# Layernorm, then causal rotary attention plus binary-weight feed-forward, added residually

A Trainium2 kernel in Tile, and a series of changes to it. Each change is traced through the code, then its result is given.

The kernel walks 128 head slots (16 batches of 8 heads) and two more that drain: slot g scores head g, finishes attention for head g-1 and projects head g-2, while feed-forward matmuls fill the gaps on PE. Projections and feed-forward tiles accumulate in PSUM tag `mm`, scores in `s`, transposes and attention outputs in `t`, and the output sums of a batch in `y0` and `y1`. ScalarE does the exponentials, ReLUs and some evacuations, VectorE the reductions and the other evacuations, GpSimd the softmax scaling and part of the rotary arithmetic. PE runs in written order throughout, VectorE only in the preamble; elsewhere data dependencies, slot releases and the edges that `behind` adds limit the order.

## The reference

~~~python
import numpy as np
import jax
import jax.numpy as jnp
def _softmax(x, axis=-1):
    return jax.nn.softmax(x, axis=axis)
def _gelu(x):
    return jax.nn.gelu(x, approximate=True)
def _silu(x):
    return jax.nn.silu(x)
def _sigmoid(x):
    return jax.nn.sigmoid(x)
def _layernorm(x, axis=-1, eps=1e-05):
    m = jnp.mean(x, axis=axis, keepdims=True)
    v = jnp.var(x, axis=axis, keepdims=True)
    return (x - m) / jnp.sqrt(v + eps)
def _scatter_add(tgt, idx, src, axis=0):
    return tgt.at[idx].add(src)
def _segment_sum(src, seg, n):
    return jax.ops.segment_sum(src, seg, n)
kernel_name = 'mk_prb_d1_jaxref_r4_ea4e85'
def setup_inputs(seed: int=0):
    np.random.seed(seed)
    _w = jnp.asarray
    def _L0_attn_setup():
        import jax, jax.numpy as jnp
        import numpy as np
        INFTY_APPROX = 1e+30
        ROTARY_BASE = 10000.0
        D_HEAD = 128
        def rope(x, base=ROTARY_BASE):
            *_, length, width = x.shape
            half = width // 2
            positions = jnp.arange(length)[:, None].astype(jnp.float32)
            ang_freqs = jnp.power(base, -jnp.arange(half) / half)[None, :]
            radians = positions * ang_freqs
            cos = jnp.cos(radians).astype(x.dtype)[None, None]
            sin = jnp.sin(radians).astype(x.dtype)[None, None]
            even, odd = jnp.split(x, 2, axis=-1)
            return jnp.concatenate([even * cos - odd * sin, even * sin + odd * cos], axis=-1)
        key = jax.random.key(seed)
        ks = jax.random.split(key, 5)
        B, T, M, H, D = (2, 512, 256, 8, D_HEAD)
        x = jax.random.normal(ks[0], (B, T, M), dtype=jnp.float32)
        scale = M ** (-0.5)
        wq = jax.random.normal(ks[1], (M, H, D), dtype=jnp.float32) * scale
        wk = jax.random.normal(ks[2], (M, H, D), dtype=jnp.float32) * scale
        wv = jax.random.normal(ks[3], (M, H, D), dtype=jnp.float32) * scale
        wo = jax.random.normal(ks[4], (H, D, M), dtype=jnp.float32) * scale
        return {'x': x, 'wq': wq, 'wk': wk, 'wv': wv, 'wo': wo}
    _L0_attn_in = _L0_attn_setup()
    def _L0_ffn_setup():
        import jax, jax.numpy as jnp
        import numpy as np
        import math
        D_IN = 256
        FEATURES = (1024, 1024, 256)
        BATCH, SEQ = (8, 512)
        def _conn_dense(kernel_bool, x):
            w = jnp.where(kernel_bool, jnp.float32(1.0), jnp.float32(-1.0))
            return x @ w
        key = jax.random.key(seed)
        kx, kk0, kk1, kk2 = jax.random.split(key, 4)
        x = jax.random.normal(kx, (BATCH, SEQ, D_IN), dtype=jnp.float32)
        k0 = jax.random.randint(kk0, (2 * D_IN, FEATURES[0]), 0, 2).astype(jnp.bool_)
        k1 = jax.random.randint(kk1, (FEATURES[0], FEATURES[1]), 0, 2).astype(jnp.bool_)
        k2 = jax.random.randint(kk2, (FEATURES[1], FEATURES[2]), 0, 2).astype(jnp.bool_)
        s0 = jnp.asarray(1.0 / math.sqrt(2 * D_IN), dtype=jnp.float32)
        s1 = jnp.asarray(1.0 / math.sqrt(FEATURES[0]), dtype=jnp.float32)
        s2 = jnp.asarray(1.0 / math.sqrt(FEATURES[1]), dtype=jnp.float32)
        return {'x': x, 'k0': k0, 'k1': k1, 'k2': k2, 's0': s0, 's1': s1, 's2': s2}
    _L0_ffn_in = _L0_ffn_setup()
    _d = {'L0_attn_x': _L0_attn_in['x'], 'L0_attn_wq': _L0_attn_in['wq'], 'L0_attn_wk': _L0_attn_in['wk'], 'L0_attn_wv': _L0_attn_in['wv'], 'L0_attn_wo': _L0_attn_in['wo'], 'L0_ffn_k0': _L0_ffn_in['k0'], 'L0_ffn_k1': _L0_ffn_in['k1'], 'L0_ffn_k2': _L0_ffn_in['k2'], 'L0_ffn_s0': _L0_ffn_in['s0'], 'L0_ffn_s1': _L0_ffn_in['s1'], 'L0_ffn_s2': _L0_ffn_in['s2']}
    _x0 = _d['L0_attn_x']
    _d['L0_attn_x'] = jax.random.normal(jax.random.fold_in(jax.random.key(seed), 1), (16, 512, 256), dtype=_x0.dtype)
    del _x0
    return _d
def reference(L0_attn_x, L0_attn_wq, L0_attn_wk, L0_attn_wv, L0_attn_wo, L0_ffn_k0, L0_ffn_k1, L0_ffn_k2, L0_ffn_s0, L0_ffn_s1, L0_ffn_s2):
    def _L0_attn_ref(x, wq, wk, wv, wo):
        import jax, jax.numpy as jnp
        import numpy as np
        INFTY_APPROX = 1e+30
        ROTARY_BASE = 10000.0
        D_HEAD = 128
        def rope(x, base=ROTARY_BASE):
            *_, length, width = x.shape
            half = width // 2
            positions = jnp.arange(length)[:, None].astype(jnp.float32)
            ang_freqs = jnp.power(base, -jnp.arange(half) / half)[None, :]
            radians = positions * ang_freqs
            cos = jnp.cos(radians).astype(x.dtype)[None, None]
            sin = jnp.sin(radians).astype(x.dtype)[None, None]
            even, odd = jnp.split(x, 2, axis=-1)
            return jnp.concatenate([even * cos - odd * sin, even * sin + odd * cos], axis=-1)
        B, T, M = x.shape
        q = jnp.einsum('bim,mhd->bhid', x, wq)
        k = jnp.einsum('bim,mhd->bhid', x, wk)
        v = jnp.einsum('bim,mhd->bhid', x, wv)
        q = rope(q)
        k = rope(k)
        s = jnp.einsum('bhid,bhjd->bhij', q, k) / jnp.asarray(D_HEAD, q.dtype)
        i = jnp.arange(T)[:, None]
        j = jnp.arange(T)[None, :]
        mask = (i < j)[None, None]
        s = s - jnp.asarray(INFTY_APPROX, s.dtype) * mask
        p = jax.nn.softmax(s, axis=-1)
        o = jnp.einsum('bhij,bhjd->bhid', p, v)
        return jnp.einsum('bhid,hdm->bim', o, wo)
    def _L0_ffn_ref(x, k0, k1, k2, s0, s1, s2):
        import jax, jax.numpy as jnp
        import numpy as np
        import math
        D_IN = 256
        FEATURES = (1024, 1024, 256)
        BATCH, SEQ = (8, 512)
        def _conn_dense(kernel_bool, x):
            w = jnp.where(kernel_bool, jnp.float32(1.0), jnp.float32(-1.0))
            return x @ w
        h = jnp.concatenate([x, -x], axis=-1)
        h = s0 * _conn_dense(k0, h)
        h = jax.nn.relu(h) * 2
        h = s1 * _conn_dense(k1, h)
        h = jax.nn.relu(h) * 2
        h = s2 * _conn_dense(k2, h)
        return h
    x = L0_attn_x
    xn = _layernorm(x, axis=-1)
    x = x + _L0_attn_ref(xn, L0_attn_wq, L0_attn_wk, L0_attn_wv, L0_attn_wo) + _L0_ffn_ref(xn, L0_ffn_k0, L0_ffn_k1, L0_ffn_k2, L0_ffn_s0, L0_ffn_s1, L0_ffn_s2)
    return x
_drawn_inputs = setup_inputs
def setup_inputs(seed=0):
    import zlib
    import numpy as np
    out = dict(_drawn_inputs(seed))
    spreads = {}
    factors = {'L0_attn_wq': 6.468, 'L0_attn_wk': 6.515}
    for name, (base, spread) in spreads.items():
        noise = np.random.default_rng([zlib.crc32(name.encode()), seed]).standard_normal(out[name].shape)
        drawn = base * np.exp(spread * noise) if base else spread * noise
        out[name] = jnp.asarray(drawn.astype(out[name].dtype))
    for name, factor in factors.items():
        out[name] = (out[name] * factor).astype(out[name].dtype)
    return out
~~~

## The kernel

This version passes the check below.

~~~python
from contextlib import ExitStack
import concourse.bass as bass
import concourse.tile as tile
from concourse import mybir
from concourse.bass import ts
from concourse.masks import make_causal_mask, make_identity
from concourse._compat import with_exitstack
F32 = mybir.dt.float32
F32R = mybir.dt.float32r
U8 = mybir.dt.uint8
AF = mybir.ActivationFunctionType
ALU = mybir.AluOpType
AX = mybir.AxisListType
ROTARY_BASE = 10000.0
INFTY_APPROX = 1e30
LN_EPS = 1e-5
@with_exitstack
def kernel_body(
    ctx: ExitStack,
    tc: tile.TileContext,
    x: bass.AP,
    wq: bass.AP,
    wk: bass.AP,
    wv: bass.AP,
    wo: bass.AP,
    k0: bass.AP,
    k1: bass.AP,
    k2: bass.AP,
    s0: bass.AP,
    s1: bass.AP,
    s2: bass.AP,
    cos_t: bass.AP,
    sin_t: bass.AP,
    out: bass.AP,
):
    nc = tc.nc
    P = 128
    B, T, M = x.shape
    H, D = wq.shape[1], wq.shape[2]
    HD = H * D
    F0, F1 = k0.shape[1], k1.shape[1]
    NT = T // P
    NM = M // P
    NF0, NF1 = F0 // P, F1 // P
    VH = 512 // D
    HALF = D // 2
    N_SLOTS = B * H
    wpool = ctx.enter_context(tc.tile_pool(name="weights", bufs=1))
    cpool = ctx.enter_context(tc.tile_pool(name="consts", bufs=1))
    xpool = ctx.enter_context(tc.tile_pool(name="x", bufs=2))
    npool = ctx.enter_context(tc.tile_pool(name="xn", bufs=1))
    hpool = ctx.enter_context(tc.tile_pool(name="ffn", bufs=1))
    work = ctx.enter_context(tc.tile_pool(name="work", bufs=2))
    small = ctx.enter_context(tc.tile_pool(name="small", bufs=8))
    ps_mm = ctx.enter_context(tc.tile_pool(name="ps_mm", bufs=2, space=bass.MemoryType.PSUM))
    ps_s = ctx.enter_context(tc.tile_pool(name="ps_s", bufs=2, space=bass.MemoryType.PSUM))
    ps_t = ctx.enter_context(tc.tile_pool(name="ps_t", bufs=2, space=bass.MemoryType.PSUM))
    ps_y = ctx.enter_context(tc.tile_pool(name="ps_y", bufs=1, space=bass.MemoryType.PSUM))
    def load_x(b):
        t = xpool.tile([P, NT, M], F32, tag="x", name=f"x_{b}")
        nc.sync.dma_start(t, x[b].rearrange("(c p) m -> p c m", p=P))
        return t
    xs = {0: xpool.tile([P, NT, M], F32, tag="x", name="x_0")}
    for c in range(NT):
        (nc.scalar if c % 2 else nc.sync).dma_start(xs[0][:, c, :], x[0, ts(c, P), :])
    wv_sb = wpool.tile([P, NM, HD], F32, tag="wv", name="wv_sb")
    wq_sb = wpool.tile([P, NM, HD], F32, tag="wq", name="wq_sb")
    wk_sb = wpool.tile([P, NM, HD], F32, tag="wk", name="wk_sb")
    def load_w(engine, sb, w, h0, h1):
        engine.dma_start(
            sb[:, :, h0 * D : h1 * D],
            w[:, h0:h1, :].rearrange("(c p) h d -> p c (h d)", p=P),
        )
    cos_sb = cpool.tile([P, T], F32, tag="cos", name="cos_sb")
    sin_sb = cpool.tile([P, T], F32, tag="sin", name="sin_sb")
    s_sb = cpool.tile([P, 3], F32, tag="s", name="s_sb")
    k0_sb = [
        hpool.tile([P, 2, F0], U8, tag="h1h", name=f"k0_{c}", bufs=2) for c in range(NM)
    ]
    k1_sb = work.tile([P, NF0, F1], U8, tag="v", name="k1_sb")
    k2_sb = hpool.tile([P, NF1, M], U8, tag="h1l", name="k2_sb", bufs=2)
    wo_sb = wpool.tile([P, H, M], F32, tag="wo", name="wo_sb")
    load_w(nc.sync, wq_sb, wq, 0, 2)
    load_w(nc.scalar, wk_sb, wk, 0, 2)
    nc.sync.dma_start(cos_sb, cos_t)
    nc.scalar.dma_start(sin_sb, sin_t)
    for i, s in enumerate((s0, s1, s2)):
        nc.scalar.dma_start(s_sb[:, i : i + 1], s.partition_broadcast(P))
    load_w(nc.sync, wv_sb, wv, 0, VH)
    for c in range(NM):
        nc.sync.dma_start(k0_sb[c], k0.rearrange("(i c p) f -> c p i f", p=P, c=NM)[c])
    load_w(nc.sync, wq_sb, wq, 2, H)
    load_w(nc.sync, wk_sb, wk, 2, H)
    nc.sync.dma_start(k1_sb, k1.rearrange("(c p) f -> p c f", p=P))
    load_w(nc.sync, wv_sb, wv, VH, H)
    nc.sync.dma_start(wo_sb, wo.rearrange("h d m -> d h m"))
    nc.sync.dma_start(k2_sb, k2.rearrange("(c p) f -> p c f", p=P))
    ident = cpool.tile([P, P], F32, tag="ident", name="ident")
    make_identity(nc, ident)
    causal = cpool.tile([P, P], F32, tag="causal", name="causal")
    make_causal_mask(nc, causal, mask_val=-INFTY_APPROX)
    half_sb = cpool.tile([P, NT], F32, tag="half", name="half_sb")
    nc.gpsimd.memset(half_sb, -0.5)
    w0_sb = wpool.tile([P, NM, F0], F32R, tag="w0", name="w0_sb")
    w1_sb = wpool.tile([P, NF0, F1], F32R, tag="w1", name="w1_sb")
    w2_sb = wpool.tile([P, NF1, M], F32R, tag="w2", name="w2_sb")
    sg_sb = cpool.tile([P, 3], F32, tag="sg", name="sg_sb")
    sg2_sb = cpool.tile([P, 3], F32, tag="sg2", name="sg2_sb")
    nsg_sb = cpool.tile([P, 3], F32, tag="nsg", name="nsg_sb")
    ab_sb = cpool.tile([P, 3], F32, tag="ab", name="ab_sb")
    c_sb = cpool.tile([P, 1], F32, tag="c", name="c_sb")
    def make_scales():
        neg = small.tile([P, 3], F32, tag="neg", name="neg", bufs=1)
        nc.vector.tensor_scalar(neg, s_sb, 0.0, None, ALU.is_lt)
        nc.vector.tensor_scalar(sg_sb, s_sb, 0.0, None, ALU.is_gt)
        nc.vector.tensor_tensor(sg_sb, sg_sb, neg, ALU.subtract)
        nc.vector.tensor_scalar(sg2_sb, sg_sb, 2.0, None, ALU.mult)
        nc.vector.tensor_scalar(nsg_sb, sg_sb, -1.0, None, ALU.mult)
        nc.vector.tensor_tensor(ab_sb, s_sb, sg_sb, ALU.mult)
        nc.vector.tensor_scalar(c_sb, ab_sb[:, 0:1], ab_sb[:, 1:2], 8.0, ALU.mult, ALU.mult)
        nc.vector.tensor_tensor(c_sb, c_sb, ab_sb[:, 2:3], ALU.mult)
    def make_w0():
        for c in range(NM):
            kb = hpool.tile([P, F0], F32, tag="h0h", name=f"kb_{c}")
            nc.vector.tensor_scalar(kb, k0_sb[c][:, 1, :], sg_sb[:, 0:1], None, ALU.mult)
            nc.vector.scalar_tensor_tensor(
                w0_sb[:, c, :], k0_sb[c][:, 0, :], sg_sb[:, 0:1], kb, ALU.mult, ALU.subtract
            )
    def make_w1(reduced, raised):
        for c in range(NF0):
            if c % 2:
                behind(nc.scalar.activation(
                    w1_sb[:, c, :], k1_sb[:, c, :], AF.Identity,
                    bias=nsg_sb[:, 1:2], scale=sg2_sb[:, 1:2],
                ), raised)
            else:
                behind(nc.vector.tensor_scalar(
                    w1_sb[:, c, :], k1_sb[:, c, :], sg2_sb[:, 1:2], sg_sb[:, 1:2],
                    ALU.mult, ALU.subtract,
                ), reduced)
    def make_w2(reduced):
        behind(nc.vector.tensor_scalar(
            w2_sb, k2_sb, sg2_sb[:, 2:3], sg_sb[:, 2:3], ALU.mult, ALU.subtract
        ), reduced)
    def behind(instruction, after):
        if after is not None:
            tc.add_manual_dep(instruction.ins, after.ins.name, mybir.DependencyInfo(
                mybir.DependencyClass.NoSync, mybir.DependencyReason.DATA
            ), reason="in its slot")
    xns, xnTs, halves = {}, {}, {}
    def layernorm(b, after=None):
        xt = xs[b]
        st = small.tile([P, NT, nc.vector.BN_STATS_DIM], F32, tag="st", name=f"st_{b}", bufs=2)
        mv = small.tile([P, NT, nc.vector.BN_AGGR_DIM], F32, tag="mv", name=f"mv_{b}", bufs=2)
        for c in range(NT):
            begun = nc.vector.bn_stats(st[:, c, :], xt[:, c, :])
            behind(begun, after)
            nc.vector.bn_aggr(mv[:, c, :], st[:, c, :])
        rs = small.tile([P, NT], F32, tag="rs", name=f"rs_{b}", bufs=2)
        nc.gpsimd.tensor_scalar(rs, mv[:, :, 1], LN_EPS, None, ALU.add)
        raised = nc.gpsimd.tensor_tensor(rs, rs, half_sb, ALU.pow)
        xn = npool.tile([P, NT, M], F32, tag="xn", name=f"xn_{b}")
        for c in range(NT):
            nc.vector.tensor_scalar(
                xn[:, c, :], xt[:, c, :], mv[:, c, 0:1], rs[:, c : c + 1],
                ALU.subtract, ALU.mult,
            )
        xns[b] = xn
        return raised
    def transpose_xn(b):
        xn = xns.pop(b)
        xnT = npool.tile([P, NM, T], F32, tag="xnT", name=f"xnT_{b}")
        xh = npool.tile([P, NM, T], F32R, tag="xh", name=f"xh_{b}")
        xl = npool.tile([P, NM, T], F32R, tag="xl", name=f"xl_{b}")
        xnTs[b], halves[b] = xnT, (xh, xl)
        ready = []
        for m in range(NM):
            pt = ps_t.tile([P, T], F32, tag="t", name=f"pxn_{b}_{m}")
            for c in range(NT):
                nc.tensor.transpose(pt[:, ts(c, P)], xn[:, c, ts(m, P)], ident)
            nc.vector.tensor_copy(xnT[:, m, :], pt)
            if b == 0 and m == NM - 1:
                make_scales()
            ready.append(pt)
            if b or m:
                for n, pt in enumerate(ready, m + 1 - len(ready)):
                    nc.scalar.activation(xh[:, n, :], pt, AF.Identity, scale=c_sb)
                    nc.vector.scalar_tensor_tensor(
                        xl[:, n, :], xnT[:, n, :], c_sb, xh[:, n, :].bitcast(F32),
                        ALU.mult, ALU.subtract,
                    )
                ready.clear()
            yield
    vts, qks, probs, oTs = {}, {}, {}, {}
    def project_v(b, g):
        xnT = xnTs[b]
        vt = work.tile([P, NT, VH * D], F32, tag="v", name=f"v_{b}_{g}")
        vts[b, g] = vt
        for c in range(NT):
            pv = ps_mm.tile([P, T], F32, tag="mm", name=f"pv_{b}_{g}_{c}")
            for m in range(NM):
                nc.tensor.matmul(
                    pv, xnT[:, m, ts(c, P)], wv_sb[:, m, ts(g, VH * D)],
                    start=(m == 0), stop=(m == NM - 1),
                )
            nc.scalar.copy(vt[:, c, :], pv)
            yield
    def project_qk(g):
        b, h = divmod(g, H)
        res = []
        for name, w in (("q", wq_sb), ("k", wk_sb)):
            pq = ps_mm.tile([P, T], F32, tag="mm", name=f"p{name}_{b}_{h}")
            for m in range(NM):
                nc.tensor.matmul(
                    pq, w[:, m, ts(h, D)], xnTs[b][:, m, :],
                    start=(m == 0), stop=(m == NM - 1),
                )
            sw = work.tile([P, T], F32, tag="sw", name=f"sw{name}_{b}_{h}")
            nc.scalar.copy(sw[0:HALF, :], pq[HALF:D, :])
            nc.scalar.copy(sw[HALF:D, :], pq[0:HALF, :])
            rt = work.tile([P, T], F32, tag=f"{name}T", name=f"{name}T_{b}_{h}")
            nc.vector.tensor_tensor(rt, pq, cos_sb, ALU.mult)
            nc.gpsimd.tensor_tensor(sw, sw, sin_sb, ALU.mult)
            nc.gpsimd.tensor_tensor(rt, rt, sw, ALU.add)
            res.append(rt)
        qks[g] = res
    def score_row(g, ic):
        qT, kT = qks[g]
        n = (ic + 1) * P
        ps = ps_s.tile([P, T], F32, tag="s", name=f"s_{g}_{ic}")
        nc.tensor.matmul(ps[:, :n], qT[:, ts(ic, P)], kT[:, :n], start=True, stop=True)
        nc.vector.tensor_tensor(ps[:, ts(ic, P)], ps[:, ts(ic, P)], causal, ALU.add)
        nmax = small.tile([P, 1], F32, tag="nmax", name=f"nmax_{g}_{ic}")
        reduced = nc.vector.tensor_reduce(nmax, ps[:, :n], AX.X, ALU.max, negate=True)
        p = work.tile([P, n], F32, tag=f"p{ic}", name=f"p_{g}_{ic}")
        l = small.tile([P, 1], F32, tag="l", name=f"l_{g}_{ic}")
        raised = nc.scalar.activation(p, ps[:, :n], AF.Exp, bias=nmax, accum_out=l)
        rl = small.tile([P, 1], F32, tag="rl", name=f"rl_{g}_{ic}")
        nc.vector.reciprocal(rl, l)
        nc.gpsimd.tensor_scalar(p, p, rl, 1.0, ALU.mult, ALU.mult)
        probs.setdefault(g, []).append(p)
        return reduced, raised
    def transpose_p(g, jc, pts):
        n = (NT - jc) * P
        pt = ps_t.tile([P, T], F32, tag="t", name=f"pp_{g}_{jc}")
        for ic in range(jc, NT):
            nc.tensor.transpose(pt[:, ts(ic - jc, P)], probs[g][ic][:, ts(jc, P)], ident)
        pT = work.tile([P, n], F32, tag=f"pT{jc}", name=f"pT_{g}_{jc}")
        if jc % 2 == 0:
            nc.vector.tensor_copy(pT, pt[:, :n])
        else:
            nc.scalar.copy(pT, pt[:, :n])
        pts.append(pT)
    def attend(g, pts):
        b, h = divmod(g, H)
        vt = vts[b, h // VH]
        po = ps_t.tile([P, T], F32, tag="t", name=f"po_{g}")
        for jc in range(NT):
            nc.tensor.matmul(
                po[:, jc * P :], vt[:, jc, ts(h % VH, D)], pts[jc],
                start=(jc == 0), stop=(jc == NT - 1),
            )
        oT = work.tile([P, T], F32, tag="oT", name=f"oT_{g}")
        nc.vector.tensor_copy(oT, po)
        oTs[g] = oT
        del probs[g]
    ys, y_done = {}, {}
    N_Y = H + 2 * NF1
    def add_y(b, lhsT, rhs):
        if b not in ys:
            ys[b] = [
                ps_y.tile([P, 2, M], F32, tag=f"y{i}", name=f"y{i}_{b}")
                for i in range(NT // 2)
            ]
            y_done[b] = [0] * NT
        for c in range(NT):
            nc.tensor.matmul(
                ys[b][c // 2][:, c % 2, :], lhsT[:, ts(c, P)], rhs,
                start=(y_done[b][c] == 0 and c % 2 == 0), stop=(y_done[b][c] == N_Y - 1),
                skip_group_check=True,
            )
            y_done[b][c] += 1
            yield
    def project_o(g):
        b, h = divmod(g, H)
        for _ in add_y(b, oTs.pop(g), wo_sb[:, h, :]):
            pass
    def store(b):
        assert y_done[b] == [N_Y] * NT
        xt = xs.pop(b)
        for i in range(NT // 2):
            rows = xt[:, 2 * i : 2 * i + 2, :]
            nc.vector.tensor_tensor(rows, rows, ys[b][i], ALU.add)
            nc.sync.dma_start(
                out[b, 2 * i * P : 2 * (i + 1) * P, :].rearrange("(c p) m -> p c m", p=P),
                rows,
            )
    h0s, h1s = {}, {}
    def ffn0(b, f):
        if f == 0:
            h0s[b] = [
                hpool.tile([P, NF0, T], F32R, tag=f"h0{n}", name=f"h0{n}_{b}") for n in "hl"
            ]
        ph = ps_mm.tile([P, T], F32, tag="mm", name=f"ph0_{b}_{f}")
        for c in range(NM):
            for i in range(2):
                nc.tensor.matmul(
                    ph, w0_sb[:, c, ts(f, P)], halves[b][i][:, c, :],
                    start=(c == 0 and i == 0), stop=(c == NM - 1 and i == 1),
                )
                if c < NM - 1 or i == 0:
                    yield
        hi, lo = h0s[b][0][:, f, :], h0s[b][1][:, f, :]
        nc.scalar.activation(hi, ph, AF.Relu)
        nc.vector.scalar_tensor_tensor(lo, ph, 0.0, hi.bitcast(F32), ALU.max, ALU.subtract)
        yield
    def ffn1(b, f):
        ph = ps_mm.tile([P, T], F32, tag="mm", name=f"ph1_{b}_{f}")
        for c in range(NF0):
            for i in range(2):
                nc.tensor.matmul(
                    ph, w1_sb[:, c, ts(f, P)], h0s[b][i][:, c, :],
                    start=(c == 0 and i == 0), stop=(c == NF0 - 1 and i == 1),
                )
                if c < NF0 - 1 or i == 0:
                    yield
        hi = hpool.tile([P, T], F32R, tag="h1h", name=f"h1h_{b}_{f}", bufs=2)
        lo = hpool.tile([P, T], F32R, tag="h1l", name=f"h1l_{b}_{f}", bufs=2)
        nc.scalar.activation(hi, ph, AF.Relu)
        nc.vector.scalar_tensor_tensor(lo, ph, 0.0, hi.bitcast(F32), ALU.max, ALU.subtract)
        h1s[b, f] = (hi, lo)
        yield
    def ffn2(b, f):
        for r in h1s.pop((b, f)):
            yield from add_y(b, r, w2_sb[:, f, :])
    def some(gen, n):
        for _ in range(n):
            if next(gen, gen) is gen:
                return
    def rest(*gens):
        for gen in gens:
            for _ in gen:
                pass
    def scale_wq(engine, h0, h1, after):
        for c in range(NM):
            cols = wq_sb[:, c, h0 * D : h1 * D]
            if engine is nc.scalar:
                behind(engine.mul(cols, cols, 1.0 / D), after)
            else:
                behind(engine.tensor_scalar(cols, cols, 1.0 / D, None, ALU.mult), after)
    def turn(g, part, pts):
        if 0 <= g < N_SLOTS:
            transpose_p(g, 2 * part, pts)
            transpose_p(g, 2 * part + 1, pts)
    def first_slot():
        l0 = [ffn0(0, f) for f in range(NF0)]
        project_qk(1)
        pv = project_v(0, 0)
        next(pv)
        next(pv)
        for ic in range(NT):
            reduced, raised = score_row(0, ic)
            rest(l0[ic])
            next(pv, None)
        scale_wq(nc.scalar, 2, H, raised)
        rest(*l0[NT:])
        make_w1(reduced, raised)
    def slot_of_head_0(g):
        b = g // H
        pts = []
        if b < B:
            l0 = [ffn0(b, f) for f in range(NF0)]
            project_qk(g + 1)
        else:
            l0 = [iter(())] * NF0
        last = ffn2(b - 1, NF1 - 1)
        for ic in range(NT):
            if b < B:
                score_row(g, ic)
            if ic == 0:
                rest(ffn2(b - 1, NF1 - 2))
            elif ic == 1:
                rest(ffn1(b - 1, NF1 - 1))
            else:
                rest(l0[ic - 2])
        turn(g - 1, 0, pts)
        rest(l0[2])
        project_o(g - 2)
        rest(l0[3])
        turn(g - 1, 1, pts)
        rest(l0[4])
        attend(g - 1, pts)
        rest(l0[5])
        some(last, NT)
        rest(l0[6], last, l0[7])
    def slot_of_head_1(g):
        b = g // H
        pts = []
        if b < B:
            project_qk(g + 1)
            xs_next(b + 1)
            tile = ffn1(b, 0)
        else:
            tile = iter(())
        for ic, n in enumerate((0, 4, 3, 3)):
            if b < B:
                reduced, _ = score_row(g, ic)
            if ic == 0 and g > 1:
                project_o(g - 2)
            some(tile, n)
        if g == 1:
            make_w2(reduced)
        turn(g - 1, 0, pts)
        some(tile, 4)
        turn(g - 1, 1, pts)
        rest(tile)
        if g - 1 < N_SLOTS:
            attend(g - 1, pts)
        if b:
            store(b - 1)
    def slot(g):
        b, h = divmod(g, H)
        pts = []
        if g + 1 < N_SLOTS:
            project_qk(g + 1)
        tile = ffn1(b, h - 1)
        turned = transpose_xn(b + 1) if h == H - 2 and b + 1 < B else iter(())
        for ic in range(NT):
            reduced, _ = score_row(g, ic)
            if ic == 0:
                rest(ffn2(b, h - 2))
            else:
                some(tile, 4)
            if ic % 2 == 0:
                next(turned, None)
        turn(g - 1, 0, pts)
        project_o(g - 2)
        turn(g - 1, 1, pts)
        rest(tile)
        attend(g - 1, pts)
        if h == 2:
            for gv in range(1, HD // (VH * D)):
                rest(project_v(b, gv))
        if b + 1 < B:
            if h == H - 4:
                layernorm(b + 1, reduced)
            if h == H - 1:
                rest(project_v(b + 1, 0))
    def xs_next(b):
        if b < B:
            xs[b] = load_x(b)
    with tc.manual_schedule(engines={mybir.EngineType.PE}):
        with tc.manual_schedule(engines={mybir.EngineType.DVE}):
            scale_wq(nc.gpsimd, 0, 2, layernorm(0))
            rest(transpose_xn(0))
            project_qk(0)
            make_w0()
        first_slot()
        for g in range(1, N_SLOTS + 2):
            (slot_of_head_0, slot_of_head_1, slot)[min(g % H, 2)](g)
_INS = [
    "L0_attn_x", "L0_attn_wq", "L0_attn_wk", "L0_attn_wv", "L0_attn_wo",
    "L0_ffn_k0", "L0_ffn_k1", "L0_ffn_k2", "L0_ffn_s0", "L0_ffn_s1", "L0_ffn_s2",
]
_OUTS = [((16, 512, 256), "float32")]
def _rope_tables(length, width):
    import numpy as np
    half = width // 2
    freqs = np.power(
        np.float32(ROTARY_BASE), -np.arange(half, dtype=np.float32) / np.float32(half)
    ).astype(np.float32)
    radians = freqs[:, None] * np.arange(length, dtype=np.float32)[None, :]
    cos, sin = np.cos(radians), np.sin(radians)
    return (
        np.concatenate([cos, cos]).astype(np.float32),
        np.concatenate([-sin, sin]).astype(np.float32),
    )
def kernel(**inputs):
    import numpy as _np
    import concourse.bacc as _bacc
    import concourse.tile as _tile
    from concourse import mybir as _mybir
    from concourse.bass_utils import run_bass_kernel_spmd as _run
    nc = _bacc.Bacc("TRN2", target_bir_lowering=False, num_devices=1)
    arrays, args = {}, []
    def give(name, a):
        arrays[name] = a
        args.append(nc.dram_tensor(name, a.shape, _mybir.dt.from_np(a.dtype), kind="ExternalInput").ap())
    for name in _INS:
        give(f"in_{name}_dram", _np.ascontiguousarray(inputs[name]))
    length = inputs["L0_attn_x"].shape[1]
    width = inputs["L0_attn_wq"].shape[2]
    for name, a in zip(("cos", "sin"), _rope_tables(length, width)):
        give(f"{name}_dram", a)
    for i, (shape, dtype) in enumerate(_OUTS):
        dt = _mybir.dt.from_np(_np.dtype(dtype))
        args.append(nc.dram_tensor(f"out_{i}_dram", shape, dt, kind="ExternalOutput").ap())
    with _tile.TileContext(nc) as tc:
        kernel_body(tc, *args)
    r = _run(nc, [arrays], core_ids=[0])
    got = tuple(r.results[0][f"out_{i}_dram"] for i in range(len(_OUTS)))
    return got[0]
~~~

## The check

Each version is built for the chip and then run in the instruction-level simulator with its race detector on. The run must end, and the outputs must be finite and agree with the reference within bounds. A version can fail by a data race (a PSUM bank conflict among them), a semaphore race, a deadlock, NaN or inf, wrong values, a read of memory that it has not written, or a refusal by the build. The simulator fills memory that was never written with NaN and refuses most reads of bytes that still belong to an earlier tile. Tile gives a tile its slot at its first write; tiles of one tag take their slots in the order in which the code first writes them, while other ready work may be reordered; a deadlock over slots is found when the kernel is built.

## Change 1, to the kernel above

This one passes the check and is taken as given; some later changes start from it.

~~~diff
--- before.py
+++ after.py
@@ -263,7 +263,6 @@
         oT = work.tile([P, T], F32, tag="oT", name=f"oT_{g}")
         nc.vector.tensor_copy(oT, po)
         oTs[g] = oT
-        del probs[g]
     ys, y_done = {}, {}
     N_Y = H + 2 * NF1
     def add_y(b, lhsT, rhs):
~~~

## Change 2, on top of change 1

~~~diff
--- before.py
+++ after.py
@@ -52,9 +52,9 @@
     hpool = ctx.enter_context(tc.tile_pool(name="ffn", bufs=1))
     work = ctx.enter_context(tc.tile_pool(name="work", bufs=2))
     small = ctx.enter_context(tc.tile_pool(name="small", bufs=8))
-    ps_mm = ctx.enter_context(tc.tile_pool(name="ps_mm", bufs=2, space=bass.MemoryType.PSUM))
+    ps_mm = ctx.enter_context(tc.tile_pool(name="ps_mm", bufs=3, space=bass.MemoryType.PSUM))
     ps_s = ctx.enter_context(tc.tile_pool(name="ps_s", bufs=2, space=bass.MemoryType.PSUM))
-    ps_t = ctx.enter_context(tc.tile_pool(name="ps_t", bufs=2, space=bass.MemoryType.PSUM))
+    ps_t = ctx.enter_context(tc.tile_pool(name="ps_t", bufs=1, space=bass.MemoryType.PSUM))
     ps_y = ctx.enter_context(tc.tile_pool(name="ps_y", bufs=1, space=bass.MemoryType.PSUM))
     def load_x(b):
         t = xpool.tile([P, NT, M], F32, tag="x", name=f"x_{b}")
@@ -175,7 +175,8 @@
         xnTs[b], halves[b] = xnT, (xh, xl)
         ready = []
         for m in range(NM):
-            pt = ps_t.tile([P, T], F32, tag="t", name=f"pxn_{b}_{m}")
+            pool, tag = (ps_t, "t") if b else (ps_s, "s")
+            pt = pool.tile([P, T], F32, tag=tag, name=f"pxn_{b}_{m}")
             for c in range(NT):
                 nc.tensor.transpose(pt[:, ts(c, P)], xn[:, c, ts(m, P)], ident)
             nc.vector.tensor_copy(xnT[:, m, :], pt)
@@ -191,7 +192,12 @@
                     )
                 ready.clear()
             yield
-    vts, qks, probs, oTs = {}, {}, {}, {}
+    Q = 32
+    NQ = P // Q
+    NB = NT * (NT + 1) // 2
+    vts, qks, zts, pTs, oTs = {}, {}, {}, {}, {}
+    def block(ic, jc):
+        return ic * (ic + 1) // 2 + jc
     def project_v(b, g):
         xnT = xnTs[b]
         vt = work.tile([P, NT, VH * D], F32, tag="v", name=f"v_{b}_{g}")
@@ -238,28 +244,32 @@
         rl = small.tile([P, 1], F32, tag="rl", name=f"rl_{g}_{ic}")
         nc.vector.reciprocal(rl, l)
         nc.gpsimd.tensor_scalar(p, p, rl, 1.0, ALU.mult, ALU.mult)
-        probs.setdefault(g, []).append(p)
+        if ic == 0:
+            zts[g] = work.tile([P, NQ, NB, Q], F32, tag="z", name=f"z_{g}")
+        nc.vector.transpose(
+            zts[g][:, :, block(ic, 0) : block(ic + 1, 0), :].rearrange("p j c a -> p c j a"),
+            p.rearrange("p (c j a) -> p c j a", j=NQ, a=Q),
+        )
         return reduced, raised
-    def transpose_p(g, jc, pts):
-        n = (NT - jc) * P
-        pt = ps_t.tile([P, T], F32, tag="t", name=f"pp_{g}_{jc}")
-        for ic in range(jc, NT):
-            nc.tensor.transpose(pt[:, ts(ic - jc, P)], probs[g][ic][:, ts(jc, P)], ident)
-        pT = work.tile([P, n], F32, tag=f"pT{jc}", name=f"pT_{g}_{jc}")
-        if jc % 2 == 0:
-            nc.vector.tensor_copy(pT, pt[:, :n])
-        else:
-            nc.scalar.copy(pT, pt[:, :n])
-        pts.append(pT)
-    def attend(g, pts):
+    def spread(g):
+        zs = zts.pop(g)
+        pT = work.tile([P, NQ, NB, Q], F32, tag="pT", name=f"pT_{g}")
+        for i in range(NQ):
+            for j in range(NQ):
+                nc.sync.dma_start(pT[ts(j, Q), i, :, :], zs[ts(i, Q), j, :, :])
+        pTs[g] = pT
+    def attend(g):
+        if not 0 <= g < N_SLOTS:
+            return
         b, h = divmod(g, H)
-        vt = vts[b, h // VH]
+        vt, pT = vts[b, h // VH], pTs.pop(g)
         po = ps_t.tile([P, T], F32, tag="t", name=f"po_{g}")
         for jc in range(NT):
-            nc.tensor.matmul(
-                po[:, jc * P :], vt[:, jc, ts(h % VH, D)], pts[jc],
-                start=(jc == 0), stop=(jc == NT - 1),
-            )
+            for ic in range(jc, NT):
+                nc.tensor.matmul(
+                    po[:, ts(ic, P)], vt[:, jc, ts(h % VH, D)], pT[:, :, block(ic, jc), :],
+                    start=(jc == 0 and ic == 0), stop=(jc == ic), skip_group_check=True,
+                )
         oT = work.tile([P, T], F32, tag="oT", name=f"oT_{g}")
         nc.vector.tensor_copy(oT, po)
         oTs[g] = oT
@@ -347,10 +357,6 @@
                 behind(engine.mul(cols, cols, 1.0 / D), after)
             else:
                 behind(engine.tensor_scalar(cols, cols, 1.0 / D, None, ALU.mult), after)
-    def turn(g, part, pts):
-        if 0 <= g < N_SLOTS:
-            transpose_p(g, 2 * part, pts)
-            transpose_p(g, 2 * part + 1, pts)
     def first_slot():
         l0 = [ffn0(0, f) for f in range(NF0)]
         project_qk(1)
@@ -361,12 +367,12 @@
             reduced, raised = score_row(0, ic)
             rest(l0[ic])
             next(pv, None)
+        spread(0)
         scale_wq(nc.scalar, 2, H, raised)
         rest(*l0[NT:])
         make_w1(reduced, raised)
     def slot_of_head_0(g):
         b = g // H
-        pts = []
         if b < B:
             l0 = [ffn0(b, f) for f in range(NF0)]
             project_qk(g + 1)
@@ -382,19 +388,16 @@
                 rest(ffn1(b - 1, NF1 - 1))
             else:
                 rest(l0[ic - 2])
-        turn(g - 1, 0, pts)
-        rest(l0[2])
+        if b < B:
+            spread(g)
         project_o(g - 2)
-        rest(l0[3])
-        turn(g - 1, 1, pts)
-        rest(l0[4])
-        attend(g - 1, pts)
-        rest(l0[5])
+        rest(l0[2], l0[3])
+        attend(g - 1)
+        rest(l0[4], l0[5])
         some(last, NT)
         rest(l0[6], last, l0[7])
     def slot_of_head_1(g):
         b = g // H
-        pts = []
         if b < B:
             project_qk(g + 1)
             xs_next(b + 1)
@@ -409,17 +412,14 @@
             some(tile, n)
         if g == 1:
             make_w2(reduced)
-        turn(g - 1, 0, pts)
-        some(tile, 4)
-        turn(g - 1, 1, pts)
+        if b < B:
+            spread(g)
         rest(tile)
-        if g - 1 < N_SLOTS:
-            attend(g - 1, pts)
+        attend(g - 1)
         if b:
             store(b - 1)
     def slot(g):
         b, h = divmod(g, H)
-        pts = []
         if g + 1 < N_SLOTS:
             project_qk(g + 1)
         tile = ffn1(b, h - 1)
@@ -432,11 +432,10 @@
                 some(tile, 4)
             if ic % 2 == 0:
                 next(turned, None)
-        turn(g - 1, 0, pts)
+        spread(g)
         project_o(g - 2)
-        turn(g - 1, 1, pts)
         rest(tile)
-        attend(g - 1, pts)
+        attend(g - 1)
         if h == 2:
             for gv in range(1, HD // (VH * D)):
                 rest(project_v(b, gv))
~~~

The change transposes `p` with `nc.vector.transpose` and SBUF-to-SBUF DMAs through new `z` and `pT` tiles, regroups `attend`'s matmuls, and moves PSUM buffers from `ps_t` to `ps_mm`. Two things are to be checked: whether `z` and `pT` beside the double-buffered `p` tags fit SBUF, and whether each block of `po` starts on cleared written-bits under the single `start`.

Five pools are opened before `work`. `weights` takes 80 KiB per partition (`w1_sb` 32, six others 8 each), `consts` a little over 5, `x` 8, `xn` 16 and `ffn` 40, about 149.2 KiB together. The Trainium skill's SBUF page leaves about 208 KiB usable, so `work` finds under 59 KiB.

In `work`, every tag has two buffers. `v` takes 16 KiB; `sw`, `qT`, `kT` and `oT` take 4 each; `p0` to `p3` take 2·(0.5+1+1.5+2) = 10. A `z` tile is 4·10·32 floats, 5 KiB, so `z` and `pT` take 10 each. The sum is 62 KiB, more than 3 KiB over what is left, before `small` is counted.

In `attend`, `start` is set only at jc = 0, ic = 0. The Trainium skill's PSUM page says such a matmul clears the bits of the whole bank on the quadrants written, here all four. Blocks ic = 1 to 3 then overwrite at jc = 0 and add afterwards. That place holds, but the pool `work` cannot be placed.

Verdict: the build refuses it.

Result: the version was refused by the build.

~~~text
ValueError: Not enough space for pool "work" with 62 kb per partition, max_allocated=0 in MemoryType.SB. There was 58.625 kb per partition left
  Pool allocated at kernel.py:53
  line 497, in kernel: kernel_body(tc, *args)
~~~

## Change 3, on top of change 1

~~~diff
--- before.py
+++ after.py
@@ -52,9 +52,9 @@
     hpool = ctx.enter_context(tc.tile_pool(name="ffn", bufs=1))
     work = ctx.enter_context(tc.tile_pool(name="work", bufs=2))
     small = ctx.enter_context(tc.tile_pool(name="small", bufs=8))
-    ps_mm = ctx.enter_context(tc.tile_pool(name="ps_mm", bufs=2, space=bass.MemoryType.PSUM))
+    ps_mm = ctx.enter_context(tc.tile_pool(name="ps_mm", bufs=3, space=bass.MemoryType.PSUM))
     ps_s = ctx.enter_context(tc.tile_pool(name="ps_s", bufs=2, space=bass.MemoryType.PSUM))
-    ps_t = ctx.enter_context(tc.tile_pool(name="ps_t", bufs=2, space=bass.MemoryType.PSUM))
+    ps_t = ctx.enter_context(tc.tile_pool(name="ps_t", bufs=1, space=bass.MemoryType.PSUM))
     ps_y = ctx.enter_context(tc.tile_pool(name="ps_y", bufs=1, space=bass.MemoryType.PSUM))
     def load_x(b):
         t = xpool.tile([P, NT, M], F32, tag="x", name=f"x_{b}")
@@ -175,7 +175,8 @@
         xnTs[b], halves[b] = xnT, (xh, xl)
         ready = []
         for m in range(NM):
-            pt = ps_t.tile([P, T], F32, tag="t", name=f"pxn_{b}_{m}")
+            pool, tag = (ps_t, "t") if b else (ps_s, "s")
+            pt = pool.tile([P, T], F32, tag=tag, name=f"pxn_{b}_{m}")
             for c in range(NT):
                 nc.tensor.transpose(pt[:, ts(c, P)], xn[:, c, ts(m, P)], ident)
             nc.vector.tensor_copy(xnT[:, m, :], pt)
@@ -191,7 +192,12 @@
                     )
                 ready.clear()
             yield
-    vts, qks, probs, oTs = {}, {}, {}, {}
+    Q = 32
+    NQ = P // Q
+    NB = NT * (NT + 1) // 2
+    vts, qks, zts, pTs, oTs = {}, {}, {}, {}, {}
+    def block(ic, jc):
+        return ic * (ic + 1) // 2 + jc
     def project_v(b, g):
         xnT = xnTs[b]
         vt = work.tile([P, NT, VH * D], F32, tag="v", name=f"v_{b}_{g}")
@@ -232,34 +238,38 @@
         nc.vector.tensor_tensor(ps[:, ts(ic, P)], ps[:, ts(ic, P)], causal, ALU.add)
         nmax = small.tile([P, 1], F32, tag="nmax", name=f"nmax_{g}_{ic}")
         reduced = nc.vector.tensor_reduce(nmax, ps[:, :n], AX.X, ALU.max, negate=True)
-        p = work.tile([P, n], F32, tag=f"p{ic}", name=f"p_{g}_{ic}")
+        p = work.tile([P, n], F32, tag=f"p{ic}", name=f"p_{g}_{ic}", bufs=1)
         l = small.tile([P, 1], F32, tag="l", name=f"l_{g}_{ic}")
         raised = nc.scalar.activation(p, ps[:, :n], AF.Exp, bias=nmax, accum_out=l)
         rl = small.tile([P, 1], F32, tag="rl", name=f"rl_{g}_{ic}")
         nc.vector.reciprocal(rl, l)
         nc.gpsimd.tensor_scalar(p, p, rl, 1.0, ALU.mult, ALU.mult)
-        probs.setdefault(g, []).append(p)
+        if ic == 0:
+            zts[g] = work.tile([P, NQ, NB, Q], F32, tag="z", name=f"z_{g}")
+        nc.vector.transpose(
+            zts[g][:, :, block(ic, 0) : block(ic + 1, 0), :].rearrange("p j c a -> p c j a"),
+            p.rearrange("p (c j a) -> p c j a", j=NQ, a=Q),
+        )
         return reduced, raised
-    def transpose_p(g, jc, pts):
-        n = (NT - jc) * P
-        pt = ps_t.tile([P, T], F32, tag="t", name=f"pp_{g}_{jc}")
-        for ic in range(jc, NT):
-            nc.tensor.transpose(pt[:, ts(ic - jc, P)], probs[g][ic][:, ts(jc, P)], ident)
-        pT = work.tile([P, n], F32, tag=f"pT{jc}", name=f"pT_{g}_{jc}")
-        if jc % 2 == 0:
-            nc.vector.tensor_copy(pT, pt[:, :n])
-        else:
-            nc.scalar.copy(pT, pt[:, :n])
-        pts.append(pT)
-    def attend(g, pts):
+    def spread(g):
+        zs = zts.pop(g)
+        pT = work.tile([P, NQ, NB, Q], F32, tag="pT", name=f"pT_{g}")
+        for i in range(NQ):
+            for j in range(NQ):
+                nc.sync.dma_start(pT[ts(j, Q), i, :, :], zs[ts(i, Q), j, :, :])
+        pTs[g] = pT
+    def attend(g):
+        if not 0 <= g < N_SLOTS:
+            return
         b, h = divmod(g, H)
-        vt = vts[b, h // VH]
+        vt, pT = vts[b, h // VH], pTs.pop(g)
         po = ps_t.tile([P, T], F32, tag="t", name=f"po_{g}")
         for jc in range(NT):
-            nc.tensor.matmul(
-                po[:, jc * P :], vt[:, jc, ts(h % VH, D)], pts[jc],
-                start=(jc == 0), stop=(jc == NT - 1),
-            )
+            for ic in range(jc, NT):
+                nc.tensor.matmul(
+                    po[:, ts(ic, P)], vt[:, jc, ts(h % VH, D)], pT[:, :, block(ic, jc), :],
+                    start=(jc == 0 and ic == 0), stop=(jc == ic), skip_group_check=True,
+                )
         oT = work.tile([P, T], F32, tag="oT", name=f"oT_{g}")
         nc.vector.tensor_copy(oT, po)
         oTs[g] = oT
@@ -347,10 +357,6 @@
                 behind(engine.mul(cols, cols, 1.0 / D), after)
             else:
                 behind(engine.tensor_scalar(cols, cols, 1.0 / D, None, ALU.mult), after)
-    def turn(g, part, pts):
-        if 0 <= g < N_SLOTS:
-            transpose_p(g, 2 * part, pts)
-            transpose_p(g, 2 * part + 1, pts)
     def first_slot():
         l0 = [ffn0(0, f) for f in range(NF0)]
         project_qk(1)
@@ -361,12 +367,12 @@
             reduced, raised = score_row(0, ic)
             rest(l0[ic])
             next(pv, None)
+        spread(0)
         scale_wq(nc.scalar, 2, H, raised)
         rest(*l0[NT:])
         make_w1(reduced, raised)
     def slot_of_head_0(g):
         b = g // H
-        pts = []
         if b < B:
             l0 = [ffn0(b, f) for f in range(NF0)]
             project_qk(g + 1)
@@ -382,19 +388,16 @@
                 rest(ffn1(b - 1, NF1 - 1))
             else:
                 rest(l0[ic - 2])
-        turn(g - 1, 0, pts)
-        rest(l0[2])
+        if b < B:
+            spread(g)
         project_o(g - 2)
-        rest(l0[3])
-        turn(g - 1, 1, pts)
-        rest(l0[4])
-        attend(g - 1, pts)
-        rest(l0[5])
+        rest(l0[2], l0[3])
+        attend(g - 1)
+        rest(l0[4], l0[5])
         some(last, NT)
         rest(l0[6], last, l0[7])
     def slot_of_head_1(g):
         b = g // H
-        pts = []
         if b < B:
             project_qk(g + 1)
             xs_next(b + 1)
@@ -409,17 +412,14 @@
             some(tile, n)
         if g == 1:
             make_w2(reduced)
-        turn(g - 1, 0, pts)
-        some(tile, 4)
-        turn(g - 1, 1, pts)
+        if b < B:
+            spread(g)
         rest(tile)
-        if g - 1 < N_SLOTS:
-            attend(g - 1, pts)
+        attend(g - 1)
         if b:
             store(b - 1)
     def slot(g):
         b, h = divmod(g, H)
-        pts = []
         if g + 1 < N_SLOTS:
             project_qk(g + 1)
         tile = ffn1(b, h - 1)
@@ -432,11 +432,10 @@
                 some(tile, 4)
             if ic % 2 == 0:
                 next(turned, None)
-        turn(g - 1, 0, pts)
+        spread(g)
         project_o(g - 2)
-        turn(g - 1, 1, pts)
         rest(tile)
-        attend(g - 1, pts)
+        attend(g - 1)
         if h == 2:
             for gv in range(1, HD // (VH * D)):
                 rest(project_v(b, gv))
~~~

The change transposes `p` on the vector engine and by DMA through `z` and `pT`, gives tags `p0` to `p3` one buffer each, and moves PSUM buffers from `ps_t` to `ps_mm`. Two things are to be checked: whether all SBUF pools together fit a partition, and whether `spread` places every 32×32 block where `attend` reads it in `pT[:, :, block(ic, jc), :]`.

`weights` takes 80 KiB per partition, `consts` a little over 5, `x` 8, `xn` 16 and `ffn` 40. In `work`, `v` takes 16, `sw`, `qT`, `kT` and `oT` 4 each, `z` and `pT` 10 each, and the single-buffered `p0` to `p3` 0.5+1+1.5+2 = 5, so 57. That totals 206.2 KiB; `small` adds 24 column vectors of 32 padded bytes and a few statistics rows. The Trainium skill's SBUF page gives about 208 KiB, and the pools fit.

`nc.vector.transpose` turns 32×32 blocks inside a partition quadrant. Query 32i+r with key 128c+32j+a lands on partition 32i+a of `z`, at `[j, block(ic, c), r]`. The DMA for (i, j) moves partitions `ts(i, Q)` at j to partitions `ts(j, Q)` at i. So `pT` holds key 32j+a on its partition and query 32i+r in column order (i, r).

`attend` reads exactly those 128 columns against `vt[:, jc, ...]`. `block(ic + 1, 0)` exceeds `block(ic, 0)` by ic+1, so the ten blocks are disjoint and every one is where it is read. The single buffers hold too: each `p` tile is last read by the transpose in its own `score_row`, the first batch's two `pxn` tiles use `s`, and every tile left in `t` is read by instructions that need no later tile of that tag.

Verdict: it passes the check.

Result: the version passed the check.

## Change 4, on top of change 3

~~~diff
--- before.py
+++ after.py
@@ -52,9 +52,9 @@
     hpool = ctx.enter_context(tc.tile_pool(name="ffn", bufs=1))
     work = ctx.enter_context(tc.tile_pool(name="work", bufs=2))
     small = ctx.enter_context(tc.tile_pool(name="small", bufs=8))
-    ps_mm = ctx.enter_context(tc.tile_pool(name="ps_mm", bufs=3, space=bass.MemoryType.PSUM))
+    ps_mm = ctx.enter_context(tc.tile_pool(name="ps_mm", bufs=2, space=bass.MemoryType.PSUM))
     ps_s = ctx.enter_context(tc.tile_pool(name="ps_s", bufs=2, space=bass.MemoryType.PSUM))
-    ps_t = ctx.enter_context(tc.tile_pool(name="ps_t", bufs=1, space=bass.MemoryType.PSUM))
+    ps_t = ctx.enter_context(tc.tile_pool(name="ps_t", bufs=2, space=bass.MemoryType.PSUM))
     ps_y = ctx.enter_context(tc.tile_pool(name="ps_y", bufs=1, space=bass.MemoryType.PSUM))
     def load_x(b):
         t = xpool.tile([P, NT, M], F32, tag="x", name=f"x_{b}")
~~~

The change sets `ps_mm` from three buffers to two and `ps_t` from one buffer to two, leaving all other code as it is. Two things are to be checked: whether the tiles of tag `mm` can all get a slot in the written PE order with two buffers, and whether the four PSUM pools together fit the eight banks.

`project_qk` issues both matmuls of `pq` for q before those for k. `project_v` yields only after `nc.scalar.copy(vt[:, c, :], pv)`, and each `ffn0` tile is run to its end by `rest`. Only `ffn1` stays open across other PE work, and between its first and last matmul PE writes tags `s`, `t`, `y0` and `y1` alone. So one `mm` tile accumulates while the one before it is drained.

The drains do not wait on later PE work. `qT` of head g+1 replaces that of head g-1, last read by `score_row(g - 1, 3)` in the preceding slot. `h1h` of feature f replaces that of two features before, whose `ffn2` ran in an earlier slot than `ffn1(b, f)`. The earlier tiles in the `v`, `h0` and `sw` buffers are likewise last read by instructions written before the drain. Two buffers of `mm` are enough in written order.

A `[P, T]` tile of F32 is 512·4 = 2048 bytes, one bank, and `[P, 2, M]` is the same size. `ps_mm`, `ps_s` and `ps_t` take 2 banks each, and `y0` and `y1` one each. The sum is 8, so all four pools are placed.

Verdict: it passes the check.

Result: the version passed the check.

## Change 5, on top of change 3

~~~diff
--- before.py
+++ after.py
@@ -52,9 +52,9 @@
     hpool = ctx.enter_context(tc.tile_pool(name="ffn", bufs=1))
     work = ctx.enter_context(tc.tile_pool(name="work", bufs=2))
     small = ctx.enter_context(tc.tile_pool(name="small", bufs=8))
-    ps_mm = ctx.enter_context(tc.tile_pool(name="ps_mm", bufs=3, space=bass.MemoryType.PSUM))
+    ps_mm = ctx.enter_context(tc.tile_pool(name="ps_mm", bufs=2, space=bass.MemoryType.PSUM))
     ps_s = ctx.enter_context(tc.tile_pool(name="ps_s", bufs=2, space=bass.MemoryType.PSUM))
-    ps_t = ctx.enter_context(tc.tile_pool(name="ps_t", bufs=1, space=bass.MemoryType.PSUM))
+    ps_t = ctx.enter_context(tc.tile_pool(name="ps_t", bufs=2, space=bass.MemoryType.PSUM))
     ps_y = ctx.enter_context(tc.tile_pool(name="ps_y", bufs=1, space=bass.MemoryType.PSUM))
     def load_x(b):
         t = xpool.tile([P, NT, M], F32, tag="x", name=f"x_{b}")
@@ -195,7 +195,7 @@
     Q = 32
     NQ = P // Q
     NB = NT * (NT + 1) // 2
-    vts, qks, zts, pTs, oTs = {}, {}, {}, {}, {}
+    vts, qks, probs, pTs, oTs = {}, {}, {}, {}, {}
     def block(ic, jc):
         return ic * (ic + 1) // 2 + jc
     def project_v(b, g):
@@ -244,15 +244,15 @@
         rl = small.tile([P, 1], F32, tag="rl", name=f"rl_{g}_{ic}")
         nc.vector.reciprocal(rl, l)
         nc.gpsimd.tensor_scalar(p, p, rl, 1.0, ALU.mult, ALU.mult)
-        if ic == 0:
-            zts[g] = work.tile([P, NQ, NB, Q], F32, tag="z", name=f"z_{g}")
-        nc.vector.transpose(
-            zts[g][:, :, block(ic, 0) : block(ic + 1, 0), :].rearrange("p j c a -> p c j a"),
-            p.rearrange("p (c j a) -> p c j a", j=NQ, a=Q),
-        )
+        probs.setdefault(g, []).append(p)
         return reduced, raised
-    def spread(g):
-        zs = zts.pop(g)
+    def turn(g, after):
+        zs = work.tile([P, NQ, NB, Q], F32, tag="z", name=f"z_{g}")
+        for ic, p in enumerate(probs.pop(g)):
+            behind(nc.vector.transpose(
+                zs[:, :, block(ic, 0) : block(ic + 1, 0), :].rearrange("p j c a -> p c j a"),
+                p.rearrange("p (c j a) -> p c j a", j=NQ, a=Q),
+            ), after)
         pT = work.tile([P, NQ, NB, Q], F32, tag="pT", name=f"pT_{g}")
         for i in range(NQ):
             for j in range(NQ):
@@ -367,7 +367,7 @@
             reduced, raised = score_row(0, ic)
             rest(l0[ic])
             next(pv, None)
-        spread(0)
+        turn(0, reduced)
         scale_wq(nc.scalar, 2, H, raised)
         rest(*l0[NT:])
         make_w1(reduced, raised)
@@ -381,7 +381,7 @@
         last = ffn2(b - 1, NF1 - 1)
         for ic in range(NT):
             if b < B:
-                score_row(g, ic)
+                reduced, _ = score_row(g, ic)
             if ic == 0:
                 rest(ffn2(b - 1, NF1 - 2))
             elif ic == 1:
@@ -389,7 +389,7 @@
             else:
                 rest(l0[ic - 2])
         if b < B:
-            spread(g)
+            turn(g, reduced)
         project_o(g - 2)
         rest(l0[2], l0[3])
         attend(g - 1)
@@ -413,7 +413,7 @@
         if g == 1:
             make_w2(reduced)
         if b < B:
-            spread(g)
+            turn(g, reduced)
         rest(tile)
         attend(g - 1)
         if b:
@@ -432,7 +432,7 @@
                 some(tile, 4)
             if ic % 2 == 0:
                 next(turned, None)
-        spread(g)
+        turn(g, reduced)
         project_o(g - 2)
         rest(tile)
         attend(g - 1)
~~~

The change moves the vector transposes of `p` from `score_row` into `turn`, ordered behind the last `reduced`, and sets `ps_mm` and `ps_t` to two buffers each. Two things are to be checked: whether every single-buffered `p` tile is transposed before the next head needs its slot, and whether the edges that `behind` adds form no cycle with slot and data waits.

Each `p_g_ic` is written by Exp, scaled on GpSimd, and last read by its transpose in `turn(g, reduced)`. `turn` runs once in every slot from 0 to 127; slots 128 and 129 fail `b < B` and score nothing. The next write of that buffer is the Exp of `score_row(g + 1, ic)`, traced after `turn(g)`. The transposes also need a `z` buffer, freed by the DMAs of head g-2, which need a `pT` buffer freed by `attend(g - 4)`. All of these stand in earlier slots, so each single buffer is released in time.

The edge puts a transpose behind the reduction of row 3 on the same engine. That row's `s` tile needs the slot of row 1, freed once Exp of row 1 writes `p_g_1`. This waits for the transpose of `p_{g-1}_1`, which is behind the `reduced` of slot g-1.

Every step goes back, down to slot 0, where the `p` buffers are empty. No `score_row(g, ic)` reads `z_g` or `pT_g`, so the edges close no circle. The PSUM pools take 2+2+2+2 = 8 banks.

Verdict: it passes the check.

Result: the version passed the check.

## Change 6, on top of change 3

~~~diff
--- before.py
+++ after.py
@@ -195,7 +195,7 @@
     Q = 32
     NQ = P // Q
     NB = NT * (NT + 1) // 2
-    vts, qks, zts, pTs, oTs = {}, {}, {}, {}, {}
+    vts, qks, probs, pTs, oTs = {}, {}, {}, {}, {}
     def block(ic, jc):
         return ic * (ic + 1) // 2 + jc
     def project_v(b, g):
@@ -244,15 +244,15 @@
         rl = small.tile([P, 1], F32, tag="rl", name=f"rl_{g}_{ic}")
         nc.vector.reciprocal(rl, l)
         nc.gpsimd.tensor_scalar(p, p, rl, 1.0, ALU.mult, ALU.mult)
-        if ic == 0:
-            zts[g] = work.tile([P, NQ, NB, Q], F32, tag="z", name=f"z_{g}")
-        nc.vector.transpose(
-            zts[g][:, :, block(ic, 0) : block(ic + 1, 0), :].rearrange("p j c a -> p c j a"),
-            p.rearrange("p (c j a) -> p c j a", j=NQ, a=Q),
-        )
+        probs.setdefault(g, []).append(p)
         return reduced, raised
-    def spread(g):
-        zs = zts.pop(g)
+    def turn(g, after):
+        zs = work.tile([P, NQ, NB, Q], F32, tag="z", name=f"z_{g}")
+        for ic, p in enumerate(probs.pop(g)):
+            behind(nc.vector.transpose(
+                zs[:, :, block(ic, 0) : block(ic + 1, 0), :].rearrange("p j c a -> p c j a"),
+                p.rearrange("p (c j a) -> p c j a", j=NQ, a=Q),
+            ), after)
         pT = work.tile([P, NQ, NB, Q], F32, tag="pT", name=f"pT_{g}")
         for i in range(NQ):
             for j in range(NQ):
@@ -367,7 +367,7 @@
             reduced, raised = score_row(0, ic)
             rest(l0[ic])
             next(pv, None)
-        spread(0)
+        turn(0, reduced)
         scale_wq(nc.scalar, 2, H, raised)
         rest(*l0[NT:])
         make_w1(reduced, raised)
@@ -381,7 +381,7 @@
         last = ffn2(b - 1, NF1 - 1)
         for ic in range(NT):
             if b < B:
-                score_row(g, ic)
+                reduced, _ = score_row(g, ic)
             if ic == 0:
                 rest(ffn2(b - 1, NF1 - 2))
             elif ic == 1:
@@ -389,7 +389,7 @@
             else:
                 rest(l0[ic - 2])
         if b < B:
-            spread(g)
+            turn(g, reduced)
         project_o(g - 2)
         rest(l0[2], l0[3])
         attend(g - 1)
@@ -413,7 +413,7 @@
         if g == 1:
             make_w2(reduced)
         if b < B:
-            spread(g)
+            turn(g, reduced)
         rest(tile)
         attend(g - 1)
         if b:
@@ -432,7 +432,7 @@
                 some(tile, 4)
             if ic % 2 == 0:
                 next(turned, None)
-        spread(g)
+        turn(g, reduced)
         project_o(g - 2)
         rest(tile)
         attend(g - 1)
~~~

The change collects `p` tiles in `probs` and transposes them in `turn` after a slot's score rows, each transpose placed behind `reduced`. Two things are to be checked: whether the one buffer of each `p` tag is released before `score_row` of the next head writes it, and whether `reduced` at every call of `turn` is the reduction of that slot's last row.

`probs[g]` receives four tiles in order ic = 0 to 3, and `probs.pop(g)` in `turn` hands the same four to `enumerate`. Their accessors are Exp, the GpSimd scaling and one `nc.vector.transpose`, all traced inside slot g. The next writer of tag `p0` is the Exp of `score_row(g + 1, 0)`. The transpose needs its own row's scaling, `reduced`, and a `z` buffer that the DMAs of head g-2 free; none of these needs a score row of head g+1. The single buffer is released before the next Exp writes it.

`first_slot` rebinds `reduced` at ic = 0, 1, 2, 3 and then calls `turn(0, reduced)`. `slot_of_head_0` now keeps the value under `if b < B`, the same test that guards its `turn`. `slot_of_head_1` rebinds over four values of ic under that test too, and `slot` does so unconditionally. At every call the name holds row 3's reduction.

Row 3 needs the `s` buffer of row 1, whose Exp waits for the buffer of `p_{g-1}_1`, transposed in slot g-1. The added edges therefore point back and close no circle.

Verdict: it passes the check.

Result: the version passed the check.

## Change 7, to the kernel above

~~~diff
--- before.py
+++ after.py
@@ -52,9 +52,9 @@
     hpool = ctx.enter_context(tc.tile_pool(name="ffn", bufs=1))
     work = ctx.enter_context(tc.tile_pool(name="work", bufs=2))
     small = ctx.enter_context(tc.tile_pool(name="small", bufs=8))
-    ps_mm = ctx.enter_context(tc.tile_pool(name="ps_mm", bufs=2, space=bass.MemoryType.PSUM))
+    ps_mm = ctx.enter_context(tc.tile_pool(name="ps_mm", bufs=3, space=bass.MemoryType.PSUM))
     ps_s = ctx.enter_context(tc.tile_pool(name="ps_s", bufs=2, space=bass.MemoryType.PSUM))
-    ps_t = ctx.enter_context(tc.tile_pool(name="ps_t", bufs=2, space=bass.MemoryType.PSUM))
+    ps_t = ctx.enter_context(tc.tile_pool(name="ps_t", bufs=1, space=bass.MemoryType.PSUM))
     ps_y = ctx.enter_context(tc.tile_pool(name="ps_y", bufs=1, space=bass.MemoryType.PSUM))
     def load_x(b):
         t = xpool.tile([P, NT, M], F32, tag="x", name=f"x_{b}")
~~~

The change sets `ps_mm` from two buffers to three and `ps_t` from two buffers to one. Two things are to be checked: whether the `pp` and `po` tiles of one head can pass through the single slot of tag `t` in PE order, and whether every read of `pxn_0_0` can finish without waiting on `pxn_0_1`.

In `turn`, each `pp` tile is read by a single copy into its own `pT` tile, and the tags `pT0` to `pT3` have two buffers each. `po` is read by one `tensor_copy` into `oT`. PE writes four `pp` tiles and then `po`, and no copy needs a later tile of tag `t`. One head's five tiles could pass through one slot.

For b = 0 and m = 0 the test `if b or m:` is false. `pxn_0_0` is then copied to `xnT`, but its read by `nc.scalar.activation(xh[:, n, :], pt, AF.Identity, scale=c_sb)` is issued only in the pass m = 1. That activation needs `c_sb`, written by `make_scales`. VectorE keeps written order here, and `make_scales` stands after the second `nc.vector.tensor_copy(xnT[:, m, :], pt)`.

That copy needs `pxn_0_1`, whose transposes need the only slot of `t`. The slot is held by `pxn_0_0` until the activation has run, which closes the circle: two live tiles, one slot. PE stops there, `store(0)` is never reached, and the load of the third `x` tile starves with it.

Verdict: it deadlocks.

Result: the version deadlocked.

~~~text
DeadlockException: Deadlock detected!
Tile pxn_0_1_173 (needed by I-174, InstMatmult from kernel.py::180) is waiting for a slot of tag 't' of pool 'ps_t' (bufs=1); all of that tag's slots are held by pxn_0_0_167.
Tile x_2_1526 (needed by I-1527, InstDMACopy from kernel.py::61) is waiting for a slot of tag 'x' of pool 'x' (bufs=2); all of that tag's slots are held by x_0_88, x_1_388.
If the tiles on a line above must be live at the same time, raise bufs= for their tag or give some of them another tag.
  line 498, in kernel: with _tile.TileContext(nc) as tc:
~~~

## Change 8, on top of change 3

~~~diff
--- before.py
+++ after.py
@@ -52,9 +52,9 @@
     hpool = ctx.enter_context(tc.tile_pool(name="ffn", bufs=1))
     work = ctx.enter_context(tc.tile_pool(name="work", bufs=2))
     small = ctx.enter_context(tc.tile_pool(name="small", bufs=8))
-    ps_mm = ctx.enter_context(tc.tile_pool(name="ps_mm", bufs=3, space=bass.MemoryType.PSUM))
+    ps_mm = ctx.enter_context(tc.tile_pool(name="ps_mm", bufs=2, space=bass.MemoryType.PSUM))
     ps_s = ctx.enter_context(tc.tile_pool(name="ps_s", bufs=2, space=bass.MemoryType.PSUM))
-    ps_t = ctx.enter_context(tc.tile_pool(name="ps_t", bufs=1, space=bass.MemoryType.PSUM))
+    ps_t = ctx.enter_context(tc.tile_pool(name="ps_t", bufs=2, space=bass.MemoryType.PSUM))
     ps_y = ctx.enter_context(tc.tile_pool(name="ps_y", bufs=1, space=bass.MemoryType.PSUM))
     def load_x(b):
         t = xpool.tile([P, NT, M], F32, tag="x", name=f"x_{b}")
@@ -175,8 +175,7 @@
         xnTs[b], halves[b] = xnT, (xh, xl)
         ready = []
         for m in range(NM):
-            pool, tag = (ps_t, "t") if b else (ps_s, "s")
-            pt = pool.tile([P, T], F32, tag=tag, name=f"pxn_{b}_{m}")
+            pt = ps_t.tile([P, T], F32, tag="t", name=f"pxn_{b}_{m}")
             for c in range(NT):
                 nc.tensor.transpose(pt[:, ts(c, P)], xn[:, c, ts(m, P)], ident)
             nc.vector.tensor_copy(xnT[:, m, :], pt)
~~~

The change sets `ps_mm` and `ps_t` to two buffers each and allocates every `pxn` tile from `ps_t` under tag `t`, the first batch's included. Two things are to be checked: whether both `pxn_0` tiles can hold slots of tag `t` until `c_sb` is ready and `xh` is written, and whether two buffers of tag `mm` serve the interleaved projections and `ffn` tiles.

Tag `t` has two buffers, and its first two tiles are `pxn_0_0` and `pxn_0_1`. In the pass m = 0 the test `if b or m:` is false, so `pxn_0_0` stays live into the pass m = 1. The transposes into `pxn_0_1` use the second buffer and read `xn` and `ident`. VectorE copies that tile, then `make_scales` produces `c_sb`, and the two `xh` activations read both tiles and free them. The next tile of the tag is `po_0` in slot 1. From b = 1 on, each `pxn` tile is read in its own pass. Both tiles of the first batch can be held.

In tag `mm`, `project_qk`, `project_v` and `ffn0` finish one tile's matmuls before the next tile begins. `ffn1` is spread over a slot, but only after `project_qk(g + 1)` and before any `project_v`, so no other `mm` tile opens meanwhile. The drains go to `sw`, `qT`, `kT`, `v`, `h0` and `h1` buffers whose earlier readers, on PE or another engine (GpSimd for `sw`), are all written before them in the code. One tile fills while one drains, and two buffers serve; the banks are 2+2+2+2 = 8.

Verdict: it passes the check.

Result: the version passed the check.
